# A change to a kernel

A Trainium2 kernel in raw Bass. Each change is traced through the code before it is run; then its result is given, and at the end why.

## The inputs

From the reference program:

~~~python
kernel_name = 'mk_conv_preact_d2_conv_nhwc64_r2_232b6f'
~~~

The reference program's inputs, by name, type and shape:

~~~text
x: float32 [8, 128, 128, 32]
L0_conv_w15: float32 [5, 5, 96, 32]
L0_conv_b15: float32 [32]
L0_conv_w25: float32 [5, 5, 32, 32]
L0_conv_b25: float32 [32]
L0_conv_w13: float32 [3, 3, 96, 32]
L0_conv_b13: float32 [32]
L0_conv_w23: float32 [3, 3, 32, 32]
L0_conv_b23: float32 [32]
L0_conv_w12: float32 [2, 2, 96, 32]
L0_conv_b12: float32 [32]
L0_conv_w22: float32 [2, 2, 32, 32]
L0_conv_b22: float32 [32]
L0_conv_wd1: float32 [3, 3, 32, 32]
L0_conv_bd1: float32 [32]
L0_conv_wd2: float32 [3, 3, 32, 32]
L0_conv_bd2: float32 [32]
L0_conv_wd3: float32 [3, 3, 32, 32]
L0_conv_bd3: float32 [32]
L0_conv_wca: float32 [1, 1, 32, 96]
L0_conv_bca: float32 [96]
L0_conv_wcb: float32 [3, 3, 128, 32]
L0_conv_bcb: float32 [32]
L0_conv_bn_gamma: float32 [32]
L0_conv_bn_beta: float32 [32]
L0_conv_bn_mean: float32 [32]
L0_conv_bn_var: float32 [32]
L0_conv_whf: float32 [1, 1, 96, 32]
L0_conv_bhf: float32 [32]
L1_conv_codebook: float32 [512, 32]
~~~

## The kernel

This version passes the check below. Parts that the changes do not touch are left out, as marked.

~~~python
import numpy as np
import concourse.bass as bass
from concourse import mybir
from concourse.alu_op_type import AluOpType as ALU
from contextlib import ExitStack
ACT = mybir.ActivationFunctionType
F32 = mybir.dt.float32
F32R = mybir.dt.float32r
U32 = mybir.dt.uint32
P = 128
IMAGES, HEIGHT, WIDTH, CH = 8, 128, 128, 32
CODES = 512
ROWS = HEIGHT // 2
COLS = WIDTH // 2
BLK = 4
JN = COLS // BLK
PAD = 2
RP = ROWS + 2 * PAD
HALF = JN // 2
MAP = JN * ROWS
XCHUNKS = 8
CW = WIDTH // XCHUNKS * CH
SIDE_LL = 3
TILES = WIDTH
JTILES = TILES // JN
CTILES = TILES // XCHUNKS
XTURN = 10
LEAD, REAR = 9, 16
BANKS = 4
PARTS = 3
STACKED = 16 * BLK
KST = PARTS * CH + 2
LEAK = 0.3
PRIMED = 1
GN_EPS, BN_EPS = 1e-5, 1e-3
LL, HL, LH, HH = range(4)
BANDS = (LH, HL, HH)
CONVS = {
    "w15": (3, (-2, -1, 0, 1, 2), (-2, -1, 0, 1, 2)),
    "w13": (3, (-1, 0, 1), (-1, 0, 1)),
    "w25": (1, (-2, -1, 0, 1, 2), (-2, -1, 0, 1, 2)),
    "w12": (3, (0, 1), (0, 1)),
    "w23": (1, (-1, 0, 1), (-1, 0, 1)),
    "w22": (1, (0, 1), (0, 1)),
    "wd1": (1, (-2, 0, 2), (-2, 0, 2)),
    "wd2": (1, (-2, 0, 2), (-2, 0, 2)),
    "wd3": (1, (-2, 0, 2), (-2, 0, 2)),
    "wca": (3, (0,), (0,)),
    "wcb": (4, (-1, 0, 1), (-1, 0, 1)),
    "whf": (3, (0,), (0,)),
}
OWN, EDGE, LEFT, RIGHT = range(4)
KINDS = {"w15": (OWN, EDGE), "w13": (OWN, LEFT, RIGHT), "w25": (OWN, EDGE), "w12": (OWN, RIGHT),
         "w23": (OWN, EDGE), "w22": (OWN, EDGE), "wd1": (OWN, EDGE), "wd2": (OWN, EDGE), "wd3": (OWN, EDGE),
         "wca": (OWN,), "wcb": (OWN, LEFT, RIGHT), "whf": (OWN,)}
PACKED = {"w23": ((-1, False), (0, True)), "w22": ((0, True),)}
def row_offsets(name, kind):
    if kind == EDGE and name in PACKED:
        return [off for off, _ in PACKED[name]]
    return CONVS[name][1]
def maps_of(name, kind):
    return range(CONVS[name][0] if kind in (OWN, EDGE) else 1)
def weight_slots():
    slots, first = {}, {}
    for name in CONVS:
        first[name] = len(slots)
        for kind in KINDS[name]:
            for m in maps_of(name, kind):
                for ky in range(len(row_offsets(name, kind))):
                    slots[name, m, kind, ky] = len(slots)
    first["end"] = len(slots)
    return slots, first
SLOTS, FIRST = weight_slots()
NW = FIRST["end"]
ORDER = ["w15", "w13", "w25", "w12", "w23", "w22", "wd1", "wd2", "wd3"]
GROUP = {}
for _n in ORDER:
    for _h in range(2):
        GROUP[_n, _h] = len(GROUP)
for _m in range(3):
    for _h in range(2):
        GROUP["wca", _m, _h] = len(GROUP)
for _n in ("whf", "wcb"):
    for _h in range(2):
        GROUP[_n, _h] = len(GROUP)
NG = len(GROUP)
RING = 4
assert NG % RING == 0
COL = {n: i for i, n in enumerate(["b15", "b13", "b12", "b25", "b23", "b22", "bd1", "bd2", "bd3", "bca0", "bca1",
                                   "bca2", "bcb", "bn_gamma", "bn_beta", "bn_mean", "bn_var", "bhf"])}
def bank_turns():
    turns = []
    for c in range(XCHUNKS):
        turns.append(("ychunk", c))
        for t in range(c * CTILES, (c + 1) * CTILES):
            if t % CTILES == XTURN:
                turns.append(("xchunk", c))
            if t == TILES - 4:
                turns.append(("mean1",))
            if t == TILES - 2:
                turns.append(("var1",))
            turns.append(("tile", t))
    return turns
TURNS = bank_turns()
BANK = {x: i % BANKS for i, x in enumerate(TURNS)}
RUN_ENDS = [x[1] for x, y in zip(TURNS, TURNS[1:] + [("end",)]) if x[0] == "tile" and y[0] not in ("tile", "ychunk")]
def make_plan():
    plan = []
    for n in ORDER:
        pairs = [(kind, half) for kind in KINDS[n] for half in range(2)]
        if n == "w22":
            pairs.sort(key=lambda x: x[1])
        for kind, half in pairs:
            for m in maps_of(n, kind):
                for ky in range(len(row_offsets(n, kind))):
                    plan.append(("mm", n, half, m, kind, ky))
    for m in range(3):
        for half in range(2):
            plan.append(("mm", "wca", half, m, OWN, 0))
    for m in range(4):
        if m == 3:
            plan += [("mm", "whf", half, 2, OWN, 0) for half in range(2)]
        for half in range(2):
            for ky in range(3):
                plan.append(("mm", "wcb", half, m, OWN, ky))
        if m in (1, 2):
            plan += [("mm", "whf", half, m - 1, OWN, 0) for half in range(2)]
        plan.append(("cbmap", m))
    for half in range(2):
        for kind in (LEFT, RIGHT):
            for ky in range(3):
                plan.append(("mm", "wcb", half, 0, kind, ky))
    at = {LEAD: [("mean2",)], LEAD + 6: [("var2",)], LEAD + 9: [("bias2",)], LEAD + 10: [("side",)]}
    places = [i for i in range(LEAD + 12, len(plan) - REAR)
              if not (plan[i][1] in ("w22", "wd1", "wd2", "wd3") and plan[i][4] != OWN and plan[i][2] == 1)]
    for k, x in enumerate(TURNS):
        at.setdefault(places[k * len(places) // len(TURNS)], []).append(x)
    out = []
    for i, x in enumerate(plan):
        out += at.get(i, [])
        out.append(x)
    return out
PLAN = make_plan()
MAKER = {"w25": "w15", "w23": "w13", "w22": "w12", "wd2": "wd1", "wd3": "wd2", "wca": "wd3"}
LEAKY = ORDER
HAS_EDGE = ["w15", "w13", "w12", "wd1", "wd2"]
def last_products():
    seen = {}
    for i, x in enumerate(PLAN):
        if x[0] == "mm":
            key = ("wca", x[3], x[2]) if x[1] == "wca" else (x[1], x[2])
            seen.setdefault(key, []).append(i)
    return {k: (v[0], v[-1]) for k, v in seen.items()}
SPAN = last_products()
MAP_DONE = [max(j for j in range(i) if PLAN[j][0] == "mm") for i, x in enumerate(PLAN) if x[0] == "cbmap"]
EDGES = ((slice(0, P // 2), slice(1, JN), slice(0, JN - 1)),
         (slice(P // 2, P), slice(0, JN - 1), slice(1, JN)))
SIDES = ((0, slice(P - CH, P), slice(0, JN - 1), slice(1, JN)),
         (1, slice(0, CH), slice(1, JN), slice(0, JN - 1)))
def wait(eng, sem, value):
    if not isinstance(value, int) or value > 0:
        eng.wait_ge(sem, value)
def wait_apart(eng, sem, value, passed):
    wait(eng, sem, value)
    eng.sem_inc(passed, 1)
def conv_vq_kernel(nc, x, weights, params, codes4, codebook, ident, group_mean, part_mask, out):
    ctx = ExitStack()
    with ctx:
        def sb(name, shape, dt=F32):
            return ctx.enter_context(nc.sbuf_tensor(name, shape, dt))
        def sem(name):
            return ctx.enter_context(nc.semaphore(name))
        w_sb = sb("w_sb", [P, NW, P])
        prm = sb("prm", [P, len(COL)])
        idn = sb("idn", [P, P])
        gmean = sb("gmean", [P, P])
# ... lines 177 to 189 left out
        brest = sd[:, :].rearrange("p s j e i -> p (s j e i)")
        bands = [sb(f"bands{i}", [P, 2, JN, 2, ROWS]) for i in range(2)]
        hf = [[sb(f"hf{m}{k}", [P, JN, RP]) for k in range(2)] for m in range(3)]
        lln = sb("lln", [P, JN, RP])
        side = [sb(f"side{k}", [P, JN, RP]) for k in range(2)]
        ha = [sb(f"ha{k}", [P, JN, RP]) for k in range(2)]
        hb = [sb(f"hb{k}", [P, JN, RP]) for k in range(2)]
        br = [sb(f"br{m}", [P, JN, ROWS]) for m in range(3)]
        z = sb("z", [P, 2, HALF, ROWS])
        hsum = sb("hsum", [P, JN, ROWS])
        ync = sb("ync", [P, 2, CW])
        vqc = sb("vqc", [P, 2, CW])
# ... lines 202 to 224 left out
        ring = [ctx.enter_context(nc.psum_tensor(f"ring{i}", [P, HALF, ROWS], F32)) for i in range(RING)]
        score = [ctx.enter_context(nc.psum_tensor(f"score{i}", [P, CODES], F32)) for i in range(4)]
# ... lines 227 to 245 left out
        s_hfw = sem("s_hfw")
# ... lines 247 to 251 left out
        s_phf = sem("s_phf")
        s_pside = sem("s_pside")
        s_cbmap = sem("s_cbmap")
        s_band = sem("s_band")
# ... lines 256 to 262 left out
        s_yl = sem("s_yl")
        s_ysth = sem("s_ysth")
# ... lines 265 to 267 left out
        s_yT = sem("s_yT")
# ... lines 269 to 279 left out
        LEAKY_TILE = {"w15": ha, "w13": hb, "w12": ha, "wd1": ha, "wd2": hb, "wd3": ha}
# ... lines 281 to 283 left out
        def rounds(eng, body):
            body(0, 0, True, False, True)
            for b in range(1, IMAGES - 1):
                body(b, b % 2, True, True, True)
            body(IMAGES - 1, 1, True, True, False)
            body(IMAGES, 0, False, True, False)
        def own(tile, half, rows=slice(PAD, PAD + ROWS)):
            return tile[:, half * HALF:(half + 1) * HALF, rows]
        def raw(par, slot):
            return bands[par][:, slot // 2, :, slot % 2, :]
        @block.sync
        def _(sp):
            def load(b, k):
                wait(sp, s_xord, XCHUNKS * b + k - 1)
                for e in range(2):
                    sp.dma_start(xnat[e * ROWS:(e + 1) * ROWS, k % 2, :],
                                 xv[b, e, :, k * CW:(k + 1) * CW] if isinstance(b, int) else
                                 xv[bass.ds(b, 1), e, :, k * CW:(k + 1) * CW].rearrange("b i n -> (b i) n")
                                 ).then_inc(s_x[k % 2], 16)
            def store(v, c):
                sp.wait_ge(s_add, PRIMED + XCHUNKS * v + c + 1)
                for e in range(2):
                    sp.dma_start(ov[v, e, :, c * CW:(c + 1) * CW] if isinstance(v, int) else
                                 ov[bass.ds(v, 1), e, :, c * CW:(c + 1) * CW].rearrange("b i n -> (b i) n"),
                                 vqc[e * ROWS:(e + 1) * ROWS, c % 2, :]).then_inc(s_store[c % 2], 16)
# ... lines 309 to 315 left out
            def stack(v, j):
                if j >= 2:
                    wait_apart(sp, s_tile, TILES * v + JTILES * (j - 1), s_passed[2])
                sp.wait_ge(s_yl, JN * v + j + 1)
                for g in range(BLK):
                    sp.dma_start(yst[CH:2 * CH, j % 2, g].bitcast(F32),
                                 yl[g * CH:(g + 1) * CH, j % 2].bitcast(F32)).then_inc(s_yst[j % 2], 16)
            def body(b, par, conv, quant, nxt):
                early = 4 if quant else XCHUNKS
                if nxt:
# ... lines 326 to 340 left out
        def _(pe):
            def transpose4(dst, src, last):
                for n in range(4):
                    t = nc.tensor.transpose(dst[:, n * P:(n + 1) * P], src(n), idn[:, :])
                t.then_inc(last, 1)
            def bank_free(v, turn, quant, nxt):
                u = TURNS.index(turn) - BANKS
                while u >= 0:
# ... lines 349 to 355 left out
                    if what == "tile" and quant:
                        pe.wait_ge(s_idx, TILES * v + k + 1)
                        return
                    if what in ("mean1", "var1") and nxt:
                        pe.wait_ge((s_dev if what == "mean1" else s_veps)[0], v + 3)
                        return
                    u -= BANKS
                if quant:
                    pe.wait_ge(s_parts, v + 1)
            def xchunk(b, k, bank):
                pe.wait_ge(s_xord, XCHUNKS * b + k + 1)
                transpose4(score[bank], lambda n: xord[:, k % 2, n * P:(n + 1) * P], s_xT)
            def combine(which, src, bank, ready, n, done):
                pe.wait_ge(ready, n + 1)
                nc.tensor.matmul(score[bank][:, 0:1], gmean[:, :], src, start=True, stop=True).then_inc(done, 1)
            def mean(which, n, bank):
                combine(which, mv[which][:, 0:1], bank, s_agg[which], n, s_mean[which])
            def var(which, n, bank):
                combine(which, vsum[which][:, :], bank, s_dev[which], n, s_var[which])
            def bias2(v):
                pe.wait_ge(s_neg, v + 1)
                pe.wait_ge(s_cbs, v + 1)
                nc.tensor.matmul(score[2][:, :], factors[:, :], cbs[:, :], start=True, stop=True)\
                    .then_inc(s_bias, 1)
            def yview(par, wp, j):
                return bands[par][:, wp, j].rearrange("p e i -> p (e i)")
            def ychunk(v, par, c):
                transpose4(score[BANK["ychunk", c]], lambda n: yview(par, n % 2, 2 * c + n // 2), s_yT)
            def tile(v, t):
                j = t // JTILES
                if t % JTILES == 0:
                    pe.wait_ge(s_ysth, 2 * (JN * v + j + 1))
                    pe.wait_ge(s_yst[j % 2], STACKED * ((JN // 2) * v + j // 2 + 1))
                wp, g = t % JTILES // BLK, t % BLK
                nc.tensor.matmul(score[BANK["tile", t]][:, :], yst[0:KST, j % 2, g, wp], cst[0:KST, :],
                                 start=True, stop=True).then_inc(s_tile, 1)
            def source(n, m, kind):
                if kind in (LEFT, RIGHT):
                    return side[kind - LEFT]
                if n == "wcb" and m == 0:
                    return lln
                if n == "wcb":
                    return hf[m - 1][0]
                if n in ("w15", "w13", "w12", "whf"):
                    return hf[m][kind]
                return {"w25": ha, "w23": hb, "w22": ha, "wd1": hb, "wd2": ha, "wd3": hb, "wca": ha}[n][kind]
            def inputs_ready(b, n, half, m, kind):
                if n == "w15" and half == 0:
                    pe.wait_ge(s_hfw, 6 * b + (m + 1 if kind == 0 else m + 4))
                elif n == "w13" and kind == LEFT and half == 0:
                    pe.wait_ge(s_side, b + 1)
                elif n in MAKER and m == 0:
                    if kind == 0:
                        pe.wait_ge(s_leaky, len(LEAKY) * 2 * b + GROUP[MAKER[n], half] + 1)
                    elif half == 0:
                        pe.wait_ge(s_edge, len(HAS_EDGE) * b + HAS_EDGE.index(MAKER[n]) + 1)
                elif n == "wd1":
                    if kind == 0:
# ... lines 414 to 416 left out
                elif n == "wcb":
                    if kind != OWN:
                        if kind == LEFT and half == 0:
                            pe.wait_ge(s_pside, b + 1)
                    elif m == 0:
                        if half == 0:
# ... lines 423 to 427 left out
            def product(i, b, n, half, m, kind, ky, seen):
# ... lines 429 to 431 left out
                if i == first:
                    wait(pe, s_free, NG * b + g - (RING - 1))
                if (n, half, m, kind) not in seen:
                    seen.add((n, half, m, kind))
# ... lines 436 to 445 left out
                elif i in MAP_DONE:
                    t.then_inc(s_cbmap, 1)
            def body(b, par, conv, quant, nxt):
                seen, v = set(), b - 1
                for i, step in enumerate(PLAN):
# ... lines 451 to 453 left out
                    elif quant and what == "mean2":
                        wait(pe, s_veps[0], b + 1 if conv else b)
                        wait(pe, s_idx, TILES * v)
                        mean(1, v, 0)
                    elif quant and what == "var2":
# ... lines 459 to 470 left out
                    elif nxt and what == "mean1":
                        bank_free(v, step, quant, nxt)
                        mean(0, b + 1, BANK[step])
                    elif nxt and what == "var1":
                        bank_free(v, step, quant, nxt)
                        var(0, b + 1, BANK[step])
            pe.wait_ge(s_ident, 16)
            for k in range(XCHUNKS):
                if k >= BANKS:
                    pe.wait_ge(s_xev, k - BANKS + 1)
                xchunk(0, k, k % BANKS)
            pe.wait_ge(s_const, 16 * 4)
            pe.wait_ge(s_init, 1)
# ... lines 484 to 487 left out
        def _(act):
            def load_weights(names):
                for n in names:
                    hi = min([f for f in FIRST.values() if f > FIRST[n]])
                    act.dma_start(w_sb[:, FIRST[n]:hi, :], weights[:, FIRST[n]:hi, :]).then_inc(s_w[n], 16)
            def col(name):
                return prm[:, COL[name]:COL[name] + 1]
            def edge_copy(tiles):
                for p, src, dst in EDGES:
                    t = nc.scalar.copy(tiles[1][p, dst, PAD:PAD + ROWS], tiles[0][p, src, PAD:PAD + ROWS])
                return t
            def packed_copy(tiles, both):
                near = (0, 3) if both else (0,)
                for group in near:
                    src, dst = EDGES[group // 2][1:]
                    for shift in range(2):
                        to = abs(group - shift)
                        t = nc.scalar.copy(tiles[1][to * CH:(to + 1) * CH, dst, PAD:PAD + ROWS],
                                           tiles[0][group * CH:(group + 1) * CH, src,
                                                    PAD + shift:PAD + shift + ROWS])
                return t
            def evacuate(b, key):
                g = GROUP[key]
                n, half = key[0], key[-1]
                bank = ring[g % RING]
                act.wait_ge(s_grp, NG * b + g + 1)
                if n in LEAKY:
                    wait(act, s_leaky, len(LEAKY) * 2 * b + g - 1)
                    nc.scalar.activation(z[:, g % 2], bank[:, :, :], ACT.Identity, bias=col("b" + n[1:]))\
                        .then_inc(s_free, 1)
                    if half == 1 and n in HAS_EDGE:
                        act.wait_ge(s_leaky, len(LEAKY) * 2 * b + g + 1)
                        fill = packed_copy(LEAKY_TILE[n], n == "w13") if n in ("w13", "w12") else \
                            edge_copy(LEAKY_TILE[n])
                        fill.then_inc(s_edge, 1)
                    if half == 1 and n == "w22":
                        act.wait_ge(s_sum, 2 * b + 2)
                        edge_copy(hb).then_inc(s_yedge, 1)
                elif n == "wca":
                    m = key[1]
                    nc.scalar.activation(br[m][:, half * HALF:(half + 1) * HALF, :], bank[:, :, :],
                                         ACT.Sigmoid, bias=col(f"bca{m}")).then_inc(s_free, 1)
                elif n == "whf":
                    t = nc.scalar.activation(br[2][:, half * HALF:(half + 1) * HALF, :], bank[:, :, :],
                                             ACT.Identity, bias=bhfh[:, :], scale=0.5)
                    t.then_inc(s_free, 1)
                else:
                    nc.scalar.activation(br[0][:, half * HALF:(half + 1) * HALF, :], bank[:, :, :],
                                         ACT.Identity, bias=bnbh[:, :], scale=bnsh[:, :])
# ... lines 537 to 539 left out
            def block_of(par, j, rows=slice(0, P)):
                return bands[par][rows, :, j].rearrange("p w e i -> p w (e i)")
            def high(v, par, j):
                act.wait_ge(s_band, v + 1)
                if j >= 2:
                    act.wait_ge(s_yl, JN * v + j - 1)
                nc.scalar.copy(yh[:, j % 2], block_of(par, j)).then_inc(s_yh, 1)
            def stack_high(v, par, j, part):
                if j >= 2:
                    act.wait_ge(s_tile, TILES * v + JTILES * (j - 1))
                for g in range(BLK):
                    t = nc.scalar.copy(yst[part * CH:(part + 1) * CH, j % 2, g],
                                       block_of(par, j, slice(g * CH, (g + 1) * CH)))
                t.then_inc(s_ysth, 1)
            def weighted_sides(b):
                for k in range(3):
                    act.wait_ge(s_phf, 6 * b + 2 * k + 2)
                    for to, near, src, dst in SIDES:
                        t = nc.scalar.copy(side[to][k * CH:(k + 1) * CH, dst, PAD:PAD + ROWS],
                                           hf[k][0][near, src, PAD:PAD + ROWS])
                t.then_inc(s_pside, 1)
            def xorder(b, k):
                act.wait_ge(s_x[k % 2], 32 * ((XCHUNKS // 2) * b + k // 2 + 1))
                wait(act, s_xT, XCHUNKS * b + k - 1)
                src = xnat[:, k % 2, :].rearrange("p (j g w c) -> p w j g c", g=4, w=2, c=CH)
                dst = xord[:, k % 2, :].rearrange("p (w j g c) -> p w j g c", w=2, g=4, c=CH)
                for w in range(2):
                    t = nc.scalar.copy(dst[:, w], src[:, w])
                t.then_inc(s_xord, 1)
            def xcopy(b, k, bank):
                act.wait_ge(s_xT, XCHUNKS * b + k + 1)
                wait(act, s_dwt, XCHUNKS * b + k - 1)
                nc.scalar.copy(xt[:, k % 2].rearrange("p w j e i -> p (w j e i)"), score[bank][:, :])\
                    .then_inc(s_xev, 1)
                if k + 2 < XCHUNKS:
                    xorder(b, k + 2)
            def ycopy(v, c):
                act.wait_ge(s_yT, XCHUNKS * v + c + 1)
                act.wait_ge(s_add, PRIMED + XCHUNKS * v + max(c - 1, 0))
                dst = ync[:, c % 2, :].rearrange("p (j g w c) -> p j w g c", g=4, w=2, c=CH)
                src = score[BANK["ychunk", c]][:, :].rearrange("p (j w g c) -> p j w g c", g=4, w=2, c=CH)
                for j in range(2):
                    t = nc.scalar.copy(dst[:, j], src[:, j])
                t.then_inc(s_yev, 1)
            def normal_ll(n, par):
                wait(act, s_cbmap, 4 * (n - 1) + 1)
                nc.scalar.activation(lln[:, :, PAD:PAD + ROWS], raw(par, LL), ACT.Identity, bias=shift1[:, :],
                                     scale=scale1[:, :]).then_inc(s_lln, 1)
            def normal_own(n, par, m):
                act.wait_ge(s_norm, n + 1)
                wait(act, s_cbmap, 4 * (n - 1) + m + 2)
                nc.scalar.activation(hf[m][0][:, :, PAD:PAD + ROWS], raw(par, BANDS[m]), ACT.Identity,
                                     bias=0.0, scale=scale1[:, :]).then_inc(s_hfw, 1)
            def normal_side(n, par):
                for to, near, src, dst in SIDES:
                    for q in range(4):
                        band = raw(par, LL if q == SIDE_LL else BANDS[q])
                        t = nc.scalar.activation(side[to][q * CH:(q + 1) * CH, dst, PAD:PAD + ROWS],
                                                 band[near, src], ACT.Identity,
                                                 bias=shift1[near, :] if q == SIDE_LL else 0.0,
                                                 scale=scale1[near, :])
                t.then_inc(s_side, 1)
            def normal_edge(n, par, m):
                for p, s, d in EDGES:
                    t = nc.scalar.activation(hf[m][1][p, d, PAD:PAD + ROWS], raw(par, BANDS[m])[p, s],
                                             ACT.Identity, bias=0.0, scale=scale1[p, :])
                t.then_inc(s_hfw, 1)
            def body(b, par, conv, quant, nxt):
                v = b - 1
                for i, step in enumerate(PLAN):
                    what = step[0]
                    if nxt and i == 0:
                        for k in range(2):
                            xorder(b + 1, k)
                    if quant and what == "mean2":
                        for j in range(2):
                            high(v, 1 - par, j)
                        for part in (0, 2):
                            stack_high(v, 1 - par, 0, part)
                    elif quant and what == "tile":
                        j, k = step[1] // JTILES, step[1] % JTILES
                        if k in (1, 3) and j + 1 < JN:
                            stack_high(v, 1 - par, j + 1, k - 1)
                        if k == JTILES // 2 and j + 2 < JN:
                            high(v, 1 - par, j + 2)
                    elif quant and what == "ychunk":
                        ycopy(v, step[1])
                    elif nxt and what == "xchunk":
                        xcopy(b + 1, step[1], BANK[step])
                    elif nxt and what == "cbmap" and step[1] == 3:
                        for m in range(3):
                            normal_own(b + 1, 1 - par, m)
# ... lines 632 to 634 left out
                    elif conv and what == "cbmap" and step[1] == 1:
                        weighted_sides(b)
                    elif conv and what == "mm":
                        for key, (_, last) in SPAN.items():
                            if last == i:
                                evacuate(b, key)
                if nxt:
                    for m in range(3):
                        normal_edge(b + 1, 1 - par, m)
            for k in range(2):
                xorder(0, k)
            for k in range(XCHUNKS):
                xcopy(0, k, k % BANKS)
                if k == 4:
                    load_weights(ORDER[:1])
            load_weights([n for n in CONVS if n != ORDER[0]])
            act.wait_ge(s_zero, 1)
            for m in range(3):
                normal_own(0, 0, m)
            normal_ll(0, 0)
            act.wait_ge(s_bn, 1)
            for m in range(3):
                normal_edge(0, 0, m)
            rounds(act, body)
        @block.vector
        def _(dve):
            def after(ins, sem, value):
                ins.then_inc(sem, 1)
                dve.wait_ge(sem, value)
            def statistics(which, n, sem, base, bank, variances):
                dve.wait_ge(s_mean[which], n + 1)
                after(nc.vector.tensor_copy(mall[which][:, :], score[bank][:, 0:1]), sem, base + 1)
                after(nc.vector.tensor_tensor(dev[which][:, :], mv[which][:, 0:1], mall[which][:, :],
                                              ALU.subtract), sem, base + 2)
                nc.vector.scalar_tensor_tensor(out=vsum[which][:, :], in0=dev[which][:, :],
                                               scalar=dev[which][:, :], in1=variances, op0=ALU.mult,
                                               op1=ALU.add).then_inc(s_dev[which], 1)
            def variance(which, n, bank):
                dve.wait_ge(s_var[which], n + 1)
                nc.vector.tensor_scalar_add(veps[which][:, :], score[bank][:, 0:1], GN_EPS).then_inc(s_veps[which], 1)
                dve.wait_ge(s_rstd[which], n + 1)
            NSTEP = 2 * XCHUNKS + 5
            def xchunk(n, par, k):
                base = NSTEP * n + 2 * k
                dve.wait_ge(s_xev, XCHUNKS * n + k + 1)
                slot = xt[:, k % 2]
                nc.vector.bn_stats(st1[:, k, :], slot.rearrange("p w j e i -> p (w j e i)"))
                wait(dve, s_dwt, XCHUNKS * n + k)
                nc.vector.tensor_tensor(sd[:, 0], slot[:, 0], slot[:, 1], ALU.add).then_inc(s_dn, 1)
                nc.vector.tensor_tensor(sd[:, 1], slot[:, 1], slot[:, 0], ALU.subtract).then_inc(s_dn, 1)
                dve.wait_ge(s_dn, base + 2)
                js = slice(2 * k, 2 * k + 2)
                pair = sd[:, :].rearrange("p s j e i -> p e j s i")
                nc.vector.tensor_tensor(bands[par][:, 0, js], pair[:, 0], pair[:, 1], ALU.add)
                nc.vector.tensor_tensor(bands[par][:, 1, js], pair[:, 1], pair[:, 0], ALU.subtract)\
                    .then_inc(s_dwt, 1)
            def aggregate1(n):
                wait_apart(dve, s_dwt, XCHUNKS * (n + 1), s_passed[0])
                nc.vector.bn_aggr(mv[0][:, :], st1[:, :, :]).then_inc(s_agg[0], 1)
            def mean1(n, bank):
                statistics(0, n, s_dn, NSTEP * n + 2 * XCHUNKS, bank, mv[0][:, 1:2])
            def var1(n, par, bank):
                variance(0, n, bank)
                wait(dve, s_side, n)
                nc.vector.tensor_scalar_mul(scale1[:, :], rstd[0][:, :], 0.5).then_inc(s_dn, 1)
                nc.vector.tensor_scalar(resid[par][:, :], rstd[0][:, :], 0.25, 0.25, ALU.mult, ALU.add)\
                    .then_inc(s_dn, 1)
                nc.vector.tensor_scalar(nresid[par][:, :], rstd[0][:, :], -0.25, -0.25, ALU.mult, ALU.add)\
                    .then_inc(s_dn, 1)
                dve.wait_ge(s_dn, NSTEP * (n + 1))
                nc.vector.tensor_scalar(shift1[:, :], mall[0][:, :], rstd[0][:, :], -2.0, ALU.mult, ALU.mult)\
                    .then_inc(s_norm, 1)
            def leaky(b, n, half):
                g = GROUP[n, half]
                js = slice(half * HALF, (half + 1) * HALF)
                dst = own(LEAKY_TILE[n][0], half) if n in LEAKY_TILE else br[("w25", "w23", "w22").index(n)][:, js, :]
                dve.wait_ge(s_free, NG * b + g + 1)
                nc.vector.scalar_tensor_tensor(out=dst, in0=z[:, g % 2], scalar=LEAK, in1=z[:, g % 2],
                                               op0=ALU.mult, op1=ALU.max).then_inc(s_leaky, 1)
            def branch_pair(b, half):
                js = slice(half * HALF, (half + 1) * HALF)
                dve.wait_ge(s_leaky, len(LEAKY) * 2 * b + GROUP["w23", half] + 1)
                nc.vector.tensor_tensor(br[0][:, js, :], br[0][:, js, :], br[1][:, js, :], ALU.add)\
                    .then_inc(s_dc, 1)
            def branch_sum(b, half):
                js = slice(half * HALF, (half + 1) * HALF)
                dve.wait_ge(s_leaky, len(LEAKY) * 2 * b + GROUP["w22", half] + 1)
                dve.wait_ge(s_dc, 2 * b + half + 1)
                nc.vector.tensor_tensor(own(hb[0], half), br[0][:, js, :], br[2][:, js, :], ALU.add)\
                    .then_inc(s_sum, 1)
            ESTEP, LSTEP, QSTEP = 6, 4, 2 + 2 + 1 + 3
            def upper_bands(b, par):
                base = ESTEP * b
                dve.wait_ge(s_side, b + 1)
                after(nc.vector.tensor_tensor(hsum[:, :, :], raw(par, HL), raw(par, HH), ALU.add), s_de, base + 1)
                after(nc.vector.tensor_tensor(raw(par, HH), raw(par, HL), raw(par, HH), ALU.subtract),
# ... lines 731 to 735 left out
                t.then_inc(s_de, 1)
                wait_apart(dve, s_de, base + 3, s_passed[0])
                after(nc.vector.bn_aggr(mvh[:, :], sth[:, :, :]), s_de, base + 4)
                after(nc.vector.scalar_tensor_tensor(out=hsq[:, :], in0=mvh[:, 0:1], scalar=mvh[:, 0:1],
                                                     in1=mvh[:, 1:2], op0=ALU.mult, op1=ALU.add), s_de, base + 5)
                nc.vector.tensor_scalar(hvar[:, :], hsq[:, :], resid[par][:, :], resid[par][:, :],
                                        ALU.mult, ALU.mult).then_inc(s_de, 1)
                dve.wait_ge(s_free, NG * b + GROUP["whf", 1] + 1)
                nc.vector.scalar_tensor_tensor(out=raw(par, LH), in0=raw(par, LH), scalar=0.25, in1=br[2][:, :, :],
                                               op0=ALU.mult, op1=ALU.add)
            def lower_bands(b, par, half):
                js = slice(half * HALF, (half + 1) * HALF)
                base = LSTEP * (2 * b + half)
                low, high = raw(par, LL)[:, js], raw(par, LH)[:, js]
                dve.wait_ge(s_free, NG * b + GROUP["wcb", half] + 1)
                after(nc.vector.tensor_tensor(br[0][:, js, :], br[0][:, js, :], br[1][:, js, :], ALU.mult),
                      s_dl, base + 1)
# ... lines 753 to 758 left out
            def finish(v, par):
                base = QSTEP * v
                wait_apart(dve, s_dl, LSTEP * 2 * (v + 1), s_passed[0])
                nc.vector.bn_aggr(mv[1][:, :], st2[:, :, :]).then_inc(s_agg[1], 1)
                for out_lh, res in ((raw(par, LL), nresid), (raw(par, LH), resid)):
                    t = nc.vector.scalar_tensor_tensor(out=out_lh, in0=raw(par, HH), scalar=res[par][:, :],
                                                       in1=raw(par, HL), op0=ALU.mult, op1=ALU.add)
                after(t, s_dq, base + 1)
                dve.wait_ge(s_agg[1], v + 1)
                after(nc.vector.tensor_tensor(vpart[:, :], mv[1][:, 1:2], hvar[:, :], ALU.add), s_dq, base + 2)
            def finish_rest(par):
                for out_h, res in ((raw(par, HL), nresid), (raw(par, HH), resid)):
                    t = nc.vector.scalar_tensor_tensor(out=out_h, in0=hsum[:, :, :], scalar=res[par][:, :],
                                                       in1=z[:, :].rearrange("p h j i -> p (h j) i"),
                                                       op0=ALU.mult, op1=ALU.add)
                t.then_inc(s_band, 1)
            def var2(v):
                variance(1, v, 1)
                base = QSTEP * v + 4
                after(nc.vector.tensor_scalar_mul(scale2[:, :], rstd[1][:, :], 2.0), s_dq, base + 1)
                nc.vector.tensor_scalar(factors[0:CH, :], idn[0:CH, :], 0.0, mall[1][0:CH, :],
                                        ALU.mult, ALU.subtract).then_inc(s_neg, 1)
                nc.vector.tensor_scalar(cbs[0:3 * CH, :], cb4[0:3 * CH, :], scale2[0:3 * CH, :], None, ALU.mult)\
                    .then_inc(s_cbs, 1)
            def bias2(v):
                base = QSTEP * v + 5
                hh, lo, bb = slice(0, 2 * CH), slice(2 * CH, 3 * CH), slice(3 * CH, KST)
                dve.wait_ge(s_cbs, v + 1)
                nc.vector.tensor_copy(cst[hh, :], cbs[hh, :])
                after(nc.vector.tensor_copy(chigh[lo, :], cbs[lo, :]), s_dq, base + 1)
                nc.vector.tensor_tensor(cst[lo, :], cbs[lo, :], chigh[lo, :], ALU.subtract)
                dve.wait_ge(s_bias, v + 1)
                after(nc.vector.tensor_copy(chigh[bb, :], score[2][bb, :]), s_dq, base + 2)
                after(nc.vector.scalar_tensor_tensor(out=brest[bb, :], in0=chigh[bb, :], scalar=pmask[bb, 0:1],
                                                     in1=score[2][bb, :], op0=ALU.mult, op1=ALU.add),
                      s_dq, base + 3)
                nc.vector.tensor_copy(cst[bb, :], brest[bb, :]).then_inc(s_parts, 1)
            def maximum(v, t):
                if t % CTILES == 0:
                    c = t // CTILES
                    dve.wait_ge(s_add, PRIMED + XCHUNKS * v + max(c - 1, 0))
                wait_apart(dve, s_tile, TILES * v + t + 1, s_passed[0])
                nc.vector.max(top8[:, t % 4, :], score[BANK["tile", t]][:, :]).then_inc(s_top, 1)
            def index(v, t):
                wait_apart(dve, s_top, TILES * v + t + 1, s_passed[0])
                nc.vector.max_index(idx[:, t // CTILES % 2, t % CTILES, :], top8[:, t % 4, :],
                                    score[BANK["tile", t]][:, :]).then_inc(s_idx, 1)
            def body(b, par, conv, quant, nxt):
                v = b - 1
                pending = None
                if quant:
                    finish(v, 1 - par)
                for i, step in enumerate(PLAN):
                    what = step[0]
                    if quant and what == "mean2":
                        statistics(1, v, s_dq, QSTEP * v + 2, 0, vpart[:, :])
                        finish_rest(1 - par)
                    elif quant and what == "var2":
                        var2(v)
                    elif quant and what == "bias2":
                        bias2(v)
                    elif quant and what == "tile":
                        t = step[1]
                        maximum(v, t)
                        if pending is not None:
                            index(v, pending)
                        pending = t
                        if t in RUN_ENDS:
                            index(v, t)
                            pending = None
                    elif nxt and what == "xchunk":
                        xchunk(b + 1, 1 - par, step[1])
                        if step[1] == XCHUNKS - 1:
                            aggregate1(b + 1)
                    elif nxt and what == "mean1":
                        mean1(b + 1, BANK[step])
                    elif nxt and what == "var1":
                        var1(b + 1, 1 - par, BANK[step])
                    elif conv and what == "cbmap" and step[1] == 3:
                        upper_bands(b, par)
                    elif conv and what == "mm" and step[1] == "wcb" and SPAN["wcb", step[2]][1] == i:
                        lower_bands(b, par, step[2])
                    elif conv and what == "mm":
                        n, half = step[1], step[2]
                        if n in LEAKY and SPAN[n, half][1] == i:
                            leaky(b, n, half)
                            if n == "w23":
                                branch_pair(b, half)
                            if n == "w22":
                                branch_sum(b, half)
            squares = slice(3 * CH, P)
            nc.vector.memset(factors[0:3 * CH, :], 0.0)
            nc.vector.memset(yst[3 * CH:KST].bitcast(F32).rearrange("p s g w n -> p (s g w n)"), 1.0)
            nc.vector.memset(factors[squares, :], -1.0).then_inc(s_init, 1)
            for k in range(XCHUNKS):
                xchunk(0, 0, k)
            aggregate1(0)
            mean1(0, 0)
            var1(0, 0, 1)
            dve.wait_ge(s_const, 16 * 4)
            after(nc.vector.tensor_tensor(cbs[squares, :], cb4[squares, :], cb4[squares, :], ALU.mult), s_d0, 1)
            def col(name):
                return prm[:, COL[name]:COL[name] + 1]
            nc.vector.tensor_scalar_add(bnv[:, :], col("bn_var"), BN_EPS).then_inc(s_bnv, 1)
            dve.wait_ge(s_bnr, 1)
            after(nc.vector.tensor_tensor(bns[:, :], bnr[:, :], col("bn_gamma"), ALU.mult), s_d0, 2)
            after(nc.vector.tensor_tensor(bnt[:, :], col("bcb"), col("bn_mean"), ALU.subtract), s_d0, 3)
# ... lines 866 to 869 left out
            nc.vector.tensor_scalar_mul(bhfh[:, :], col("bhf"), 0.5).then_inc(s_bn, 1)
            rounds(dve, body)
        @block.gpsimd
        def _(pool):
            def rsqrt(dst, src, done):
                nc.gpsimd.tensor_tensor(dst[:, :], src[:, :], power[:, :], ALU.pow).then_inc(done, 1)
            def norm(which, n):
                pool.wait_ge(s_veps[which], n + 1)
                rsqrt(rstd[which], veps[which], s_rstd[which])
            def gather(v, t):
                c, k = t // CTILES, t % CTILES
                if k == 0:
                    pool.wait_ge(s_store[c % 2], PRIMED + 32 * ((XCHUNKS // 2) * v + c // 2))
                wait_apart(pool, s_idx, TILES * v + t + 1, s_passed[1])
                w = 8 * (k // JTILES) + 2 * (k % BLK) + k % JTILES // BLK
                nc.gpsimd.indirect_dma_start(
                    vqc[:, c % 2, w * CH:(w + 1) * CH], None, codebook[:, :],
                    bass.IndirectOffsetOnAxis(idx[:, c % 2, k, 0:1], 0)).then_inc(s_gather[c % 2], 16)
            def low(v, par, j):
                pool.wait_ge(s_yh, JN * v + j + 1)
                if j >= 2:
                    pool.wait_ge(s_yst[j % 2], STACKED * ((JN // 2) * v + j // 2))
                nc.gpsimd.tensor_tensor(yl[:, j % 2], bands[par][:, :, j].rearrange("p w e i -> p w (e i)"),
                                        yh[:, j % 2], ALU.subtract).then_inc(s_yl, 1)
            def add(v, c):
                pool.wait_ge(s_yev, XCHUNKS * v + c + 1)
                pool.wait_ge(s_gather[c % 2], 256 * ((XCHUNKS // 2) * v + c // 2 + 1))
                nc.gpsimd.tensor_tensor(vqc[:, c % 2, :], vqc[:, c % 2, :], ync[:, c % 2, :], ALU.add)\
                    .then_inc(s_add, 1)
            def attend(b, m):
                for half in range(2):
                    js = slice(half * HALF, (half + 1) * HALF)
                    pool.wait_ge(s_free, NG * b + GROUP["wca", m, half] + 1)
                    nc.gpsimd.tensor_tensor(own(hf[m][0], half), own(hf[m][0], half), br[m][:, js, :], ALU.mult)\
                        .then_inc(s_phf, 1)
            def body(b, par, conv, quant, nxt):
                v = b - 1
                for i, step in enumerate(PLAN):
                    what = step[0]
                    if quant and what == "mean2":
                        for j in range(2):
                            low(v, 1 - par, j)
                    elif quant and what == "var2":
                        norm(1, v)
                    elif quant and what == "tile":
                        t = step[1]
                        if t % JTILES == JTILES // 2 and t // JTILES + 2 < JN:
                            low(v, 1 - par, t // JTILES + 2)
                        gather(v, t)
                        if t % CTILES == 5 and t > CTILES:
                            add(v, t // CTILES - 1)
                    elif nxt and what == "var1":
                        norm(0, b + 1)
                    elif conv and what == "mm":
                        for m in range(3):
                            if SPAN["wca", m, 1][1] == i:
# ... lines 926 to 941 left out
def block_matrices(w, name):
    rows, cols = CONVS[name][1:]
    n = FIRST[name]
    out = np.zeros((BLK, CH, len([k for k in SLOTS if k[0] == name]), BLK, CH), w.dtype)
    for (conv, m, kind, ky), slot in SLOTS.items():
        if conv != name:
            continue
# ... lines 949 to 974 left out
def kernel(**inputs):
# ... lines 976 to 981 left out
    a.update(bca0=bca[0], bca1=bca[1], bca2=bca[2])
    params = np.stack([np.tile(a[n], BLK) for n in COL], axis=1)
# ... lines 984 to 986 left out
    arrays = {
# ... lines 988 to 990 left out
        "codes4": np.ascontiguousarray(np.tile(code.T, (BLK, 1))),
        "codebook": code,
        "ident": np.eye(P, dtype=f32),
        "group_mean": np.tile(np.eye(CH, dtype=f32), (BLK, BLK)) / f32(BLK),
# ... lines 995 to 997 left out
    args = [nc.dram_tensor(f"in_{n}", arrays[n].shape, F32, kind="ExternalInput").ap() for n in names]
    out = nc.dram_tensor("out", (IMAGES, HEIGHT, WIDTH, CH), F32, kind="ExternalOutput").ap()
# ... lines 1000 to 1003 left out
~~~

## The check

Each version is built for the chip and then run in the instruction-level simulator with its race detector on. The run must end, and the outputs must be finite and agree with the reference within bounds. A version can fail by a data race, a semaphore race, a deadlock, NaN or inf, wrong values, a read of memory that it has not written, or a refusal by the build. The simulator fills memory that was never written with NaN and refuses most reads of bytes that still belong to an earlier tile.

## Change 1, to the kernel above

~~~diff
--- before.py
+++ after.py
@@ -24,8 +24,10 @@
 TILES = WIDTH
 JTILES = TILES // JN
 CTILES = TILES // XCHUNKS
-XTURN = 10
-LEAD, REAR = 9, 16
+XTURN = 3
+LEAD, REAR = 9, 12
+SHORT, LONG = 0.4, 1.4
+CHAIN = ("w22", "wd1", "wd2", "wd3")
 BANKS = 4
 PARTS = 3
 STACKED = 16 * BLK
@@ -95,15 +97,50 @@
         for t in range(c * CTILES, (c + 1) * CTILES):
             if t % CTILES == XTURN:
                 turns.append(("xchunk", c))
-            if t == TILES - 4:
+            if t == TILES - 8:
                 turns.append(("mean1",))
-            if t == TILES - 2:
+            if t == TILES - 6:
                 turns.append(("var1",))
             turns.append(("tile", t))
     return turns
 TURNS = bank_turns()
 BANK = {x: i % BANKS for i, x in enumerate(TURNS)}
-RUN_ENDS = [x[1] for x, y in zip(TURNS, TURNS[1:] + [("end",)]) if x[0] == "tile" and y[0] not in ("tile", "ychunk")]
+XDELAY = 3
+HAAR_AT = {min(c * CTILES + XTURN + XDELAY - 1, TILES - 1): c for c in range(XCHUNKS)}
+RUN_ENDS = [x[1] for x, y in zip(TURNS, TURNS[1:] + [("end",)])
+            if x[0] == "tile" and (x[1] in HAAR_AT or y[0] in ("mean1", "var1", "end"))]
+PRODUCT = 0.87
+SCORE = 0.235
+ARGMAX = 1.265
+HAAR = 2.1
+PASS = 0.61
+EVACUATE = 0.85
+def spread_turns(plan, at):
+    ends = {}
+    for i, x in enumerate(plan):
+        if x[0] == "mm" and x[1] in ORDER:
+            ends[x[1], x[2]] = i
+    work = {i: (2 if key[0] in ("w23", "w22") else 1) for key, i in ends.items()}
+    near = {j for (n, _), i in ends.items() if n in CHAIN for j in range(i - 1, i + 2)}
+    turns = list(TURNS)
+    pe = dve = 0.0
+    for i in range(LEAD + 12, len(plan) - REAR):
+        while turns and (dve <= pe + (SHORT if i in near else LONG)):
+            what = turns[0][0]
+            turn = turns.pop(0)
+            at.setdefault(i, []).append(turn)
+            pe += SCORE if what == "tile" else 2 * SCORE
+            if what == "tile":
+                dve = max(dve, pe + 0.4) + ARGMAX
+                if turn[1] in HAAR_AT:
+                    at[i].append(("haar", HAAR_AT[turn[1]]))
+                    dve += HAAR
+        if plan[i][0] == "mm":
+            pe += PRODUCT
+        if i in work:
+            dve = max(dve, pe + EVACUATE) + work[i] * PASS
+    while turns:
+        at.setdefault(len(plan) - REAR - 1, []).append(turns.pop(0))
 def make_plan():
     plan = []
     for n in ORDER:
@@ -131,10 +168,7 @@
             for ky in range(3):
                 plan.append(("mm", "wcb", half, 0, kind, ky))
     at = {LEAD: [("mean2",)], LEAD + 6: [("var2",)], LEAD + 9: [("bias2",)], LEAD + 10: [("side",)]}
-    places = [i for i in range(LEAD + 12, len(plan) - REAR)
-              if not (plan[i][1] in ("w22", "wd1", "wd2", "wd3") and plan[i][4] != OWN and plan[i][2] == 1)]
-    for k, x in enumerate(TURNS):
-        at.setdefault(places[k * len(places) // len(TURNS)], []).append(x)
+    spread_turns(plan, at)
     out = []
     for i, x in enumerate(plan):
         out += at.get(i, [])
@@ -588,6 +622,7 @@
             def normal_own(n, par, m):
                 act.wait_ge(s_norm, n + 1)
                 wait(act, s_cbmap, 4 * (n - 1) + m + 2)
+                wait(act, s_pside, n)
                 nc.scalar.activation(hf[m][0][:, :, PAD:PAD + ROWS], raw(par, BANDS[m]), ACT.Identity,
                                      bias=0.0, scale=scale1[:, :]).then_inc(s_hfw, 1)
             def normal_side(n, par):
@@ -680,6 +715,10 @@
                 slot = xt[:, k % 2]
                 nc.vector.bn_stats(st1[:, k, :], slot.rearrange("p w j e i -> p (w j e i)"))
                 wait(dve, s_dwt, XCHUNKS * n + k)
+                if n >= 2:
+                    dve.wait_ge(s_yT, XCHUNKS * (n - 2) + k + 1)
+                    dve.wait_ge(s_yl, JN * (n - 2) + 2 * k + 2)
+                    dve.wait_ge(s_ysth, 2 * (JN * (n - 2) + 2 * k + 2))
                 nc.vector.tensor_tensor(sd[:, 0], slot[:, 0], slot[:, 1], ALU.add).then_inc(s_dn, 1)
                 nc.vector.tensor_tensor(sd[:, 1], slot[:, 1], slot[:, 0], ALU.subtract).then_inc(s_dn, 1)
                 dve.wait_ge(s_dn, base + 2)
@@ -826,7 +865,7 @@
                         if t in RUN_ENDS:
                             index(v, t)
                             pending = None
-                    elif nxt and what == "xchunk":
+                    elif nxt and what == "haar":
                         xchunk(b + 1, 1 - par, step[1])
                         if step[1] == XCHUNKS - 1:
                             aggregate1(b + 1)
~~~

### Trace

1. The diff, hunk by hunk.
- Constants: `XTURN` 10→3, `REAR` 16→12; new `SHORT`, `LONG`, `CHAIN`.
- `bank_turns`: xchunk c sits before tile 16c+3; mean1 moves before tile 120 and var1 before tile 122. This alters the `BANK` values of `score`.
- `HAAR_AT` maps tile 16c+5 to c; `RUN_ENDS` is redefined; `spread_turns` places the turns and adds `("haar", c)` steps.
- `make_plan` calls `spread_turns`.
- `normal_own` gains a wait on `s_pside`.
- DVE `xchunk` gains waits on `s_yT`, `s_yl`, `s_ysth` for n >= 2.
- DVE runs `xchunk` at "haar" instead of at "xchunk".

2. Is every haar emitted? The tail `while turns: at.setdefault(len(plan) - REAR - 1, ...)` appends no haar.
- Plan length: w15 60, w13 30, w25 20, w12 16, w23 10, w22 6, wd1 to wd3 36, wca 6, wcb own 24, whf 6, cbmap 4, side products 12, so 230.
- The loop covers 21..217: 193 products and 4 cbmaps. PE time is 193·0.87 + 128·0.235 + 18·0.47, about 206.
- DVE demand is 128·1.265 + 8·2.1 + 22·0.61, about 192. Outside `near` the gap stays above 1.4−0.87 = 0.53, so little is lost. Each of the eight CHAIN ends loses about 1.3 at most.
- A shortfall is therefore a few units at worst, while the ten tiles after tile 117 hold 12.65. Haar 7 lands inside the loop; only trailing tiles could reach the tail.

3. Does the tail cross cbmap 3, where ACT's `normal_own(b + 1, ...)` waits on `s_norm`? Index 230−13 = 217 is `("cbmap", 3)`, and `out += at.get(i, [])` precedes it. Every turn, var1 included, comes before that step.

4. Banks. Each chunk before the last has 18 turns, so xchunk c has index 18c+4, bank 0 or 2 alternately. In chunk 7: ychunk 126, xchunk 130 (bank 2), tile 119 at 135, mean1 136 (bank 0), tiles 120 and 121 at 137 and 138, var1 139 (bank 3), tile 127 at 145.
- Tile 122 (140) reuses bank 0 and waits on `s_dev[0]` for v+3; DVE gives that as n+1 = b+2 = v+3.
- Index 143 reuses bank 3 after `s_veps[0]`.
- In round b=8, index 140 steps back to 132 (tile 116) and waits on `s_idx`.
- In round b=0 no tiles run. Bank 3 was last used by prologue chunk 7, read before `s_agg`, which PE mean waits on.
- The next mean2, var2, bias2 use banks 0, 1, 2 behind `s_veps[0]` and `s_idx`.

The xchunk and ychunk cases of `bank_free` are left out. On the printed lines the banks stay ordered.

5. Delayed indices. `RUN_ENDS` is now 5, 21, ..., 117, plus 119, 121, 127. Tile 2 (turn 3) stays pending across xchunk 0 (turn 4); its index follows the maximum of tile 3 (turn 5). Its bank is reused at turn 7, so PE does not wait on an index behind itself. Tile 15 crosses ychunk 1 in the same way. `top8` slot t % 4 is rewritten four tiles later, after the index. `pending` is None at each haar, mean1 and var1.

6. Can Pool block var1? Pool runs `gather(v, 121)` before `norm(0, b + 1)`, and it needs `s_idx` of tile 121. Tile 121 is a run end, so DVE issues that index before `variance` waits on `s_rstd`. No cycle. Likewise tile 127 of the previous round precedes `norm(1, v)`.

7. Can Pool block `attend`? A gather for a pending tile t before a wca end waits on DVE's step for t+1. A cycle would need PE to reach wcb map 1 before tile t+1. Six wcb map 0 products lie between the last wca product and map 1, and non-haar tiles are at most about four steps apart. It closes.

8. Bands overwritten early? Haar k for n = b+1 writes `bands[par][:, :, 2k:2k+2]`, which holds image v = n−2. Its readers:
- PE ychunk k, counted by `s_yT` to 8v+k+1.
- Pool `low` of j = 2k+1, counted by `s_yl` to 16v+2k+2. It follows `s_yh`, so ACT `high` is covered.
- ACT `stack_high`, two increments per j, counted by `s_ysth` to 2(16v+2k+2).

For v=0, k=0 the targets are 1, 2 and 4; k=3 gives 4, 8, 16; k=7 gives 8, 16 and 32. The last equal all that image produces. Each increment sits on the last of in-order operations of its engine, and the waits precede the first write of `bands`. The old place at tile 10 implied these readers; the new place at tile 5 does not imply all of those of block 2c+1, and the added waits supply the rest.

9. Do these waits deadlock? Before haar c, block 2c+1 needs ACT steps at tiles 16c+1 and 16c+3, both earlier than 16c+5. They wait on `s_tile` of 128v+16c, already issued. `low` of 2c+1 ran at tile 16c−4. ACT xcopy c waits on `s_dwt` for 8n+c−1, which is haar c−2. xcopy 2 then runs xorder 4 at tile 35, needing SP load 4; SP's body is left out, so its interleaving is undecided here. Load 4 itself waits only on xorder 2, now issued at tile 3.

10. Other buffers. `xt` slot k % 2 is rewritten only after haar k−2 signalled `s_dwt`. `sd` aliases `brest`; its last read signals `s_parts`, PE tiles wait on that, and DVE waits on `s_tile` before haar 0. The `s_dn` counts keep their order: sixteen from haars, two in mean1, three in var1, 21 = `NSTEP`. `normal_own` waits on `s_pside` n, raised by `weighted_sides(n−1)` at cbmap 1, earlier on ACT. The wait orders ACT's overwrite of `hf[m][0]` after its own read; the Trainium skill's synchronisation of engine pipelines through completion increments ("PSUM") supports it.

11. Operands and engines are unchanged; only plain waits are added on semaphores that already exist, and they only grow.

12. Weighing: the riskiest new access is the haar write into image v's bands at tile 5, closed by `dve.wait_ge(s_ysth, 2 * (JN * (n - 2) + 2 * k + 2))` with its two neighbours. What remains is the unseen SP order. No printed line yields a fault, so a pass is expected.

Verdict before the run: it passes the check (chance of passing: 83 in 100).

### Result

The version passed the check. It also gave the right result on a Trainium2 chip.

## Why change 1 passed

A near version failed with a data race:

~~~text
RaceCondition: Single-core race (core 0)
WRITE(hf00) without proper synchronization with prior op READ(hf00) which is Activation instruction #117, but this WRITE is only synchronized with Activation instructions through #116.
Prior Instruction I-6994 : ACT TensorCopy wait:S[s_phf]>=2 out=[dt.float32@side0_set+70:[[1088, 32], [68, 15], [1, 64]]] in=[dt.float32@hf00_set+104450:[[1088, 32], [68, 15], [1, 64]]] 
[cut]
~~~

From that version to this one:

~~~diff
--- before.py
+++ after.py
@@ -623,4 +623,5 @@
                 act.wait_ge(s_norm, n + 1)
                 wait(act, s_cbmap, 4 * (n - 1) + m + 2)
+                wait(act, s_pside, n)
                 nc.scalar.activation(hf[m][0][:, :, PAD:PAD + ROWS], raw(par, BANDS[m]), ACT.Identity,
                                      bias=0.0, scale=scale1[:, :]).then_inc(s_hfw, 1)
~~~

ACT's overwrite of `hf[m][0]` in `normal_own` could most easily have broken. Its earlier reader is ACT's own copy in `weighted_sides`, `hf[k][0][near, src, PAD:PAD + ROWS]`. `wait(act, s_cbmap, 4 * (n - 1) + m + 2)` counts PE work and says nothing of that copy.

The added `wait(act, s_pside, n)` does: for n=1 it needs 1, raised by the last copy of `weighted_sides(0)`. `normal_own(0, ...)` makes no wait on `s_pside`.

The near version differs by this one line. Its message names a WRITE of hf00 against ACT's copy from hf00 into side0 with `s_phf` >= 2, which is k=0 in round b=0. The writer's line is cut; it is likely `normal_own(1, ...)` with m=0. With that writer, the message shows the rule: one ACT instruction's write after another's read needs a proven completion, not queue order.

The passing kernel lacked the line. There xchunk 7 was turn 137, placed at plan index 202, after cbmap 1 at 199. Its `s_xev` increment followed the copies on ACT, and DVE carried it on through `s_dwt` and `s_agg` to `s_norm`. With `XTURN = 3` and `spread_turns` it is turn 130, likely ahead of index 199, so that indirect order was lost.

The trace in hindsight. Step 10 decided it: it names ACT's overwrite of `hf[m][0]`, its own earlier read, and the `s_pside` wait. It gives this two sentences and does not say which order the passing kernel relied on; step 12 ranks another access as riskiest.

The recounts hold: 230 plan entries, var1 at turn 139, 21 = `NSTEP`, and 1, 2, 4 up to 8, 16, 32 in step 8.

Step 2 (haar 7 inside the loop) and step 7 ("about four steps apart") rest on estimates. Step 4 leans on `bank_free` and step 9 on SP's `body`, both partly left out. The pass settles these doubts for the simulated run; the separate chip run gave the right result.

To carry over. When a turn is moved earlier in a shared plan, list which same-engine overwrite after read was ordered only through the semaphore chain that passed through that turn, and check that a wait that proves the read complete, directly or through a chain that still holds, or an explicit drain now stands before the overwrite.
